# A change to a kernel

A Trainium2 kernel in raw Bass. Each change is traced through the code before it is run; then its result is given, and at the end why.

## The inputs

The reference program's inputs, by name, type and shape:

~~~text
x: float32 [12500, 256]
src: int32 [212500]
dst: int32 [212500]
edge_weight: float32 [212500]
L0_gnn_W: float32 [256, 256]
L0_gnn_b: float32 [256]
L0_ffn_gate_w: float32 [256, 8]
L0_ffn_gate_b: float32 [8]
L0_ffn_w1: float32 [8, 256, 1024]
L0_ffn_b1: float32 [8, 1024]
L0_ffn_w2: float32 [8, 1024, 256]
L0_ffn_b2: float32 [8, 256]
~~~

## The kernel

This version passes the check below. Parts that the changes do not touch are left out, as marked.

~~~python
from contextlib import ExitStack
import concourse.bass as bass
from concourse import mybir
P = 128
ALU = mybir.AluOpType
ACT = mybir.ActivationFunctionType
F32 = mybir.dt.float32
I32 = mybir.dt.int32
AX_X = mybir.AxisListType.X
QWIN = 32
TWIN = 96
CAPACITY_FACTOR = 1.25
# ... lines 13 to 15 left out
LN_TILES = 4
# ... lines 17 to 20 left out
ROW = 260
# ... lines 22 to 24 left out
PADS = 128
GWIN = 197
BIG = 1e5
POOL_LAG = 4
LAST_LAG = 2
ROWS_LAG = 5
# ... lines 31 to 36 stand in the diff
C_RANK, C_QROW, C_TIE, C_PMOD, C_PID, C_ALL = 456, 464, 472, 480, 481, 482
def capacity_of(tokens, experts):
    return max(1, -int(-CAPACITY_FACTOR * tokens // experts))
def layout_of(n, e, experts):
# ... lines 41 to 46 left out
    real = 3 * (edge_tiles // group) + sum(edge_tiles % group > k * third for k in range(3))
# ... lines 48 to 59 left out
def schedule_of(tiles, experts, tokens, real):
    thirds = 3 * tiles
    assert real == thirds - 1
    raw = 3 * RAW_GROUPS
    events = []
# ... lines 65 to 74 left out
    plan_at, after, ready = {}, {}, 0
# ... lines 76 to 80 left out
    assert ready == full
    done, queue, pending = set(), [], []
    def once(kind, v):
        if (kind, v) not in done:
            done.add((kind, v))
            events.append((kind, v))
    def plan(v, t):
        events.append(("plan", v))
        queue.append((v, t))
    moments = scaled = 0
    for t in range(-2, real - 1):
        if t >= 0:
            events.append(("mm", t))
        if t == thirds - 3:
            events.append(("gnn", c))
        if 0 <= t + 1 < raw:
            events.append(("rn", t + 1))
        if t + 2 < raw:
            events.append(("raw", t + 2))
        if 0 <= t < raw:
            events.append(("turn", t))
            events.append(("add", t))
        if moments < batches and (t + 2) * batches >= moments * (raw - 6):
            events.append(("ln", moments))
            moments += 1
        if scaled < moments - 1 or (scaled < batches and moments == batches):
            events.append(("lm", scaled))
            scaled += 1
        if 0 <= t - FLAG_AT < CHECKS:
            events.append(("check", t - FLAG_AT))
        if t < raw:
# ... lines 112 to 123 stand in the diff
            events.append(("ra", stage[3]))
        if stage[1] is not None:
            events += [("x2", stage[1]), ("st", stage[1])]
        if t == thirds - 3:
            events += [("x2", c), ("st", c)]
        part = None
        if pending:
            part = pending.pop(0)
            events.append(part)
        if stage[3] is not None:
            events.append(("rk", stage[3]))
        if stage[2] is not None:
            events.append(("lg", stage[2]))
        if not pending and queue and queue[0][1] + HOLD <= t + 1:
            v, _ = queue.pop(0)
            pending += [("l1", v), ("l2", v)]
        coming = pending[0][1] if pending and pending[0][0] == "l1" else None
        if coming is not None:
            once("hl", coming)
            once("hn", coming)
        if stage[1] is not None:
            events.append(("nn", stage[1]))
        if t == thirds - 3:
            events.append(("nn", c))
        events.append(("turn", t))
        events.append(("add", t))
        if part and part[0] == "l1":
            events.append(("th", part[1]))
        if part and part[0] == "l2":
            events.append(("z", part[1]))
        if stage[0] is not None:
            events.append(("gnn", stage[0]))
        if t == thirds - 3:
            events.append(("rb", c - 1))
        for v in plan_at.get(t, ()):
            plan(v, t)
        if coming is not None:
            once("tf", coming)
    def rest():
        if not pending and queue:
            v, _ = queue.pop(0)
            pending.extend([("l1", v), ("l2", v)])
        if pending:
# ... lines 167 to 176 left out
            events.append((kind, v))
            if kind == "l2":
                events.append(("z", v))
    for v in plan_at.get(real - 1, ()):
        plan(v, real - 1)
    assert not pending
    first, second = queue[0][0], queue[1][0]
    events += [("mm", real - 1), ("tn", c)]
    once("hl", first)
    once("hn", first)
    events += [("turn", real - 1), ("add", real - 1), ("lg", c)]
    once("tf", first)
    events += [("gnn", a), ("gnn", b), ("ra", c), ("x2", a), ("x2", b), ("rk", c), ("st", a), ("st", b), ("nn", a),
               ("nn", b), ("rb", c), ("l1", first), ("tn", a), ("tn", b), ("th", first)]
    for v in plan_at.get(real, ()):
# ... lines 192 to 198 left out
    events.append(("pads",))
    planned = full
    def plan_last():
        nonlocal planned
        if planned < visits:
            plan(planned, None)
            done.add(("hl", planned))
# ... lines 206 to 212 left out
    order, seen, first, second, rows = [], set(), [], [], []
    for event in events:
        order.append(event)
        seen.add(event)
        if event[0] == "plan":
            first.append(event[1])
            second.append(event[1])
            if event[1] >= full:
                rows.append(event[1])
        for kind, waiting, last in (("wa", first, "l1"), ("wb", second, "z")):
            for v in list(waiting):
                if v < 2 or (last, v - 2) in seen:
                    order.append((kind, v))
                    seen.add((kind, v))
                    waiting.remove(v)
        for v in list(rows):
            if ("wb", max(v - 2, full - 1)) in seen and ("hl", full - 1) in seen and ("pads",) in seen:
# ... lines 230 to 235 stand in the diff
    return dict(events=order, full=full, visits=visits, batches=batches, after=after, turned=turned,
                pending=pending)
def gnn_moe_kernel(nc, x, src_t, dst_t, w_t, w_gnn, b_gnn, gate_w, gate_b, wfirst, wsecond, consts, pads, out,
                   sizes, F):
    N, D = x.shape
    E8 = gate_w.shape[2]
# ... lines 242 to 244 left out
    NT, G, SUBS, NC, QUEUE, QUARTERS, REAL = (sizes[q] for q in (
        "tiles", "group", "subs", "columns", "queue", "quarters", "real"))
    T = 3 * NT
    COLS = NT * G
    OFF = [0, SUBS[0], SUBS[0] + SUBS[1]]
    QOFF = [[OFF[q] + sum(QUARTERS[q][:h]) for h in range(4)] for q in range(3)]
    LAST_ROWS = N - (NT - 1) * P
    CAP = capacity_of(N, E8)
    WINDOWS = NC // GWIN
    RAW = 3 * RAW_GROUPS
    PLAN = schedule_of(NT, E8, N, REAL)
    EVENTS, V, FULL, BATCHES, AFTER, TURNED, PENDING = (PLAN[q] for q in (
        "events", "visits", "full", "batches", "after", "turned", "pending"))
    OWN = {v: min(v, NT - 1) for v in range(V)}
    SEEN0 = E8 * QUEUE + P
    ROWS = SEEN0 + PADS
    W1 = KD * F + FC
    W2 = FC * D + D
    assert max(V - NT, 0) * D + (V - FULL) * ROW <= RING * SUBS[0] * D
# ... lines 264 to 269 stand in the diff
        def sem(name):
            return ctx.enter_context(nc.semaphore(name))
        aggT = sb("aggT", [P, NC, KD])
        src_sb = sb("src_sb", [P, COLS], I32)
# ... lines 274 to 279 left out
        ones = sb("ones", [P, P])
# ... lines 281 to 285 left out
        gw_sb = sb("gw_sb", [P, KD, E8])
        gb_sb = sb("gb_sb", [P, E8])
        ints = sb("ints", [33, max(4 * V, T)], I32)
        plan_i, base_i = ints[0:1, 0:4 * V], ints[32:33, 0:T]
        offs = sb("offs", [P, NT, 3])
        shift = sb("shift", [P, 2, TWIN])
        pairs = sb("pairs", [P, 2, D])
        xrow = sb("xrow", [P, XBUFS, ROW])
        hrow = sb("hrow", [P, D])
        hTs = sb("hTs", [P, KD, P])
        st6 = sb("st6", [P, 2, 6])
        mv = sb("mv", [P, 2, 2])
# ... lines 298 to 303 stand in the diff
        pl = sb("pl", [1, 4 * E8])
        pad_i = sb("pad_i", [1, E8], I32)
        hin = sb("hin", [P, HBUFS, ROW])
# ... lines 307 to 311 left out
        flag_i = sb("flag_i", [1, 2], I32)
        flag_bc = sb("flag_bc", [P, 1])
        ps = ctx.enter_context(nc.psum_tensor("ps", [P, 8, 512], F32))
        X2, TR, IN, H, Y = 2, 3, 4, 5, 7
        ident = cst[:, C_IDENT:C_IDENT + P]
        tri = cst[:, C_TRI:C_TRI + P]
        iota = cst[:, C_IOTA:C_IOTA + 200]
        rank8 = cst[:, C_RANK:C_RANK + E8]
        qrow = cst[:, C_QROW:C_QROW + E8]
# ... lines 321 to 331 left out
        def hps(c):
            return ps[:, H + c // HALF, (c % HALF) * P:(c % HALF + 1) * P]
# ... lines 334 to 352 left out
        dst_i = space[:, at:at + COLS].bitcast(I32)
        at += COLS
        firsts = space[:, at:at + 12 * NT].rearrange("p (q h g) -> p q h g", q=3, h=4)
        at += 12 * NT
# ... lines 357 to 363 left out
        g_col = space[:, at + 2 * G:at + 3 * G].bitcast(I32)
        assert at + 3 * G <= 2 * (W1 + W2) and G * GWIN <= LN_BUFS * LN_TILES * D
        g_hot = space[:, 0:G * GWIN].rearrange("p (j c) -> p j c", c=GWIN)
        s_const, s_dst, s_wgt, s_memset, s_zero, s_pre, s_prepe, s_flag = (
            sem(q) for q in ("s_const", "s_dst", "s_wgt", "s_memset", "s_zero", "s_pre", "s_prepe", "s_flag"))
        s_src = [sem(f"s_src{u}") for u in range(2)]
        s_gate = sem("s_gate")
        s_dlink, s_general = sem("s_dlink"), sem("s_general")
        s_lnx = [sem(f"s_lnx{u}") for u in range(LN_BUFS)]
        s_lnst = [sem(f"s_lnst{u}") for u in range(LN_BUFS)]
        s_lnmv, s_lnsd, s_lnsc, s_lny = sem("s_lnmv"), sem("s_lnsd"), sem("s_lnsc"), sem("s_lny")
        s_msg = [sem(f"s_msg{u}") for u in range(RING)]
        s_rawmv, s_rawsd, s_rawsc, s_norm = sem("s_rawmv"), sem("s_rawsd"), sem("s_rawsc"), sem("s_norm")
        s_onehot, s_shift = sem("s_onehot"), sem("s_shift")
        s_mm = [sem(f"s_mm{u}") for u in range(RING)]
        s_pair, s_turned, s_added = sem("s_pair"), sem("s_turned"), sem("s_added")
        s_xt = [sem(f"s_xt{u}") for u in range(XBUFS)]
        s_n1, s_x2, s_mv, s_sd, s_stat, s_h, s_tr, s_hTs, s_log, s_ls, s_exp, s_choice, s_rank, s_route = (
            sem(q) for q in ("s_n1", "s_x2", "s_mv", "s_sd", "s_stat", "s_h", "s_tr", "s_hTs", "s_log", "s_ls", "s_exp", "s_choice",
# ... lines 383 to 388 stand in the diff
        s_w1 = [sem(f"s_w1_{b}") for b in range(2)]
        s_w2 = [sem(f"s_w2_{b}") for b in range(2)]
        s_hf, s_ft, s_hTf, s_l1, s_relu, s_l2, s_z, s_out = (
            sem(q) for q in ("s_hf", "s_ft", "s_hTf", "s_l1", "s_relu", "s_l2", "s_z", "s_out"))
        s_hid, s_hidt = sem("s_hid"), sem("s_hidt")
        s_redo, s_redope = sem("s_redo"), sem("s_redope")
        g_col_s, g_msg, g_onehot, g_mm, g_dve = (sem(q) for q in ("g_col", "g_msg", "g_onehot", "g_mm", "g_dve"))
        r_in, r_act, r_pe, r_dve, r_out, r_go = (
            sem(q) for q in ("r_in", "r_act", "r_pe", "r_dve", "r_out", "r_go"))
        s_held = {q: sem("s_held_" + q) for q in ("sp", "act", "pe", "dve", "pool")}
        def hold(eng, name, semaphore, value):
            eng.wait_ge(semaphore, value)
            if not isinstance(value, int):
                eng.sem_inc(s_held[name], 1)
        class Links:
            def __init__(self, eng, semaphore):
                self.eng, self.semaphore, self.n = eng, semaphore, 0
            def mark(self, instruction):
                instruction.then_inc(self.semaphore, 1)
                self.n += 1
            def wait(self):
                self.eng.wait_ge(self.semaphore, self.n)
            def __call__(self, instruction):
                self.mark(instruction)
                self.wait()
        def own(n):
            return 1 if n == NT - 1 else 0
        def x2_bank(n):
            return 0 if own(n) else X2
        def tr_bank(n):
            return 1 if own(n) else TR
        def normed_rows(n):
            return pairs[:, 0, :] if own(n) else hrow[:, :]
        def turned_rows(n):
            return pairs[:, 1, :].rearrange("p (k t) -> p k t", k=KD) if own(n) else hTs[:, :, :]
        def rows_of(n):
            return LAST_ROWS if n == NT - 1 else P
# ... lines 426 to 428 left out
        def arrived(t):
            return 16 * sum(SUBS[k % 3] for k in range(t % RING, t + 1, RING))
# ... lines 431 to 438 left out
        def ln_count(b, u):
            return 16 * sum(ln_parts(k) for k in range(u, b + 1, LN_BUFS))
        def ln_dram_rows(array, b, t):
            first = b * P * LN_TILES
            if b < BATCHES - 1:
                return array[first:first + P * LN_TILES, :].rearrange("(p t) d -> p t d", t=LN_TILES)
            return array[first + t * P:first + t * P + ln_rows(b, t), :]
        def ln_sbuf_rows(b, t):
            if b < BATCHES - 1:
                return ln_buf(b % LN_BUFS)
            return ln_buf(b % LN_BUFS)[0:ln_rows(b, t), t, :]
        def all_normed(eng):
# ... lines 451 to 457 stand in the diff
        def weights_used(v):
            return 16 * (v // 2 + 1)
# ... lines 460 to 462 left out
        def _(sp):
# ... lines 464 to 473 left out
                for t in range(ln_parts(b)):
                    sp.dma_start(ln_sbuf_rows(b, t), ln_dram_rows(x, b, t)).then_inc(s_lnx[u], 16)
# ... lines 476 to 482 stand in the diff
            for dst, source in ((wg_sb[:, :, :], w_gnn), (gw_sb[:, :, :], gate_w),
# ... lines 484 to 489 stand in the diff
            load_x(0)
            load_x(1)
            sp.wait_ge(s_flag, 1)
            all_normed(sp)
            def planned(v, which, most):
                return sp.snap(nc.values_load(
                    plan_i[0:1, 4 * v + which:4 * v + which + 1], engines=[mybir.EngineType.SP], min_val=0,
                    max_val=most, skip_runtime_bounds_check_because="the plan picks one of the queues"))
            def rows(v):
                sp.wait_ge(s_plan, v + 1)
                row = planned(v, 1, ROWS - P)
                if v < FULL:
                    scattered_to(sp, AFTER[v])
# ... lines 503 to 509 stand in the diff
                    sp.wait_ge(s_z, v + 1 - HBUFS)
                sp.dma_start(rows_at(v), hbuf[bass.ds(row, P), :]).then_inc(rows_sem(v), 16)
            chosen = {}
            def weights1(v):
                sp.wait_ge(s_plan, v + 1)
                expert, keep = chosen[v] = planned(v, 0, E8 - 1), planned(v, 2, 1)
                if v >= 2:
                    sp.wait_ge(s_relu, 2 * (v - 1))
                sp.dma_start(wsl[:, v % 2, 0:W1], wfirst[bass.ds(expert, 1)].rearrange("e p c -> p (e c)"),
                             cond=keep < 1).then_inc(s_w1[v % 2], 16)
            def weights2(v):
                expert, keep = chosen.pop(v)
                if v >= 2:
# ... lines 523 to 530 stand in the diff
                        skip_runtime_bounds_check_because="a queue's end lies in its part of the buffer"))
                    sp.dma_start(hbuf[bass.ds(row, PADS), :], pads).then_inc(s_pads, 16)
# ... lines 533 to 538 stand in the diff
                    weights1(key[0])
                elif kind == "wb":
                    weights2(key[0])
                elif kind == "pads":
# ... lines 543 to 545 left out
            redo = sp.value_load(flag_i[0:1, 1:2], min_val=0, max_val=1)
            with sp.If(redo >= 1):
                with sp.Fori(0, V) as v:
                    expert = sp.value_load(plan_i[0:1, bass.ds(v * 4, 1)], min_val=0, max_val=E8 - 1)
                    expert = sp.snap(expert)
                    hold(sp, "sp", r_go, v + 1)
                    for to, source in ((wsl[:, 0, 0:W1], wfirst), (wsl[:, 0, W1:W1 + W2], wsecond)):
                        sp.dma_start(to, source[bass.ds(expert, 1)].rearrange("e p c -> p (e c)")).then_inc(r_in, 16)
                    row = sp.snap(sp.value_load(plan_i[0:1, bass.ds(v * 4 + 1, 1)], min_val=0, max_val=ROWS - P))
                    sp.dma_start(hin[:, 0, :], hbuf[bass.ds(row, P), :]).then_inc(r_in, 16)
                sp.wait_ge(r_go, V + 1)
            with sp.Else():
                sp.sem_inc(s_held["sp"], 1)
        @block.gpsimd
        def _(pool):
            def gather(t):
# ... lines 562 to 568 left out
                for j in range(SUBS[q]):
# ... lines 570 to 572 left out
                    pool.indirect_dma_start(
                        out=msg[:, m + j, :], out_offset=None, in_=x if t < RAW else ln_dram,
                        in_offset=bass.IndirectOffsetOnAxis(ap=src_sb[:, col:col + 1], axis=0)).then_inc(s_msg[u], 16)
            def general():
                all_normed(pool)
                pool.wait_ge(s_flag, 1)
                fast = pool.value_load(flag_i[0:1, 0:1], min_val=0, max_val=1)
                with pool.If(fast < 1):
                    with pool.Fori(0, NT) as g:
                        hold(pool, "pool", g_col_s, g + 1)
                        for j in range(G):
                            pool.indirect_dma_start(
                                out=msg[:, j, :], out_offset=None, in_=ln_dram,
                                in_offset=bass.IndirectOffsetOnAxis(ap=g_col[:, j:j + 1], axis=0)).then_inc(g_msg, 16)
                    pool.wait_ge(s_general, 1)
                with pool.Else():
                    pool.sem_inc(s_held["pool"], 1)
# ... lines 590 to 599 stand in the diff
            def output(v):
                pool.wait_ge(s_z, v + 1)
                pool.indirect_dma_start(
                    out=out, out_offset=bass.IndirectOffsetOnAxis(ap=ids[:, v:v + 1], axis=0),
                    in_=result(v), in_offset=None, bounds_check=N - 1, oob_is_err=False).then_inc(s_out, 16)
            routed, now = {}, 0
            for kind, *key in EVENTS:
                if kind == "mm":
                    now = key[0]
                elif kind == "rb":
                    lag = POOL_LAG if key[0] < NT - 5 else LAST_LAG
                    routed.setdefault(min(now + lag, REAL - 1), []).append(key[0])
            for t in range(REAL):
                if t == RAW:
# ... lines 614 to 620 stand in the diff
                for _ in range(ahead):
                    output(stored)
                    stored += 1
# ... lines 624 to 626 left out
            for k, v in enumerate(range(stored, V)):
# ... lines 628 to 632 left out
            redo = pool.value_load(flag_i[0:1, 1:2], min_val=0, max_val=1)
            with pool.If(redo >= 1):
                pool.sem_inc(r_go, 1)
                with pool.Fori(0, V) as v:
                    hold(pool, "pool", r_dve, v * LINKS_REDO + LINKS_REDO)
                    pool.indirect_dma_start(
                        out=out, out_offset=bass.IndirectOffsetOnAxis(ap=slot_i[:, 0:1], axis=0),
                        in_=tbuf[:, :], in_offset=None, bounds_check=N - 1, oob_is_err=False).then_inc(r_out, 16)
# ... lines 641 to 645 left out
        def _(act):
# ... lines 647 to 660 left out
            def node_root(n):
                act.wait_ge(s_mv, n + 1)
                root(sd[:, own(n):own(n) + 1], mv[:, own(n), 1:2]).then_inc(s_sd, 1)
# ... lines 664 to 675 left out
            def normalize_messages(t):
                g, q, u, m = third(t)
                act.wait_ge(s_rawsc, t + 1)
                for j in range(SUBS[q]):
                    row = msg[:, m + j, :]
                    last = nc.scalar.activation(row, row, ACT.Identity, bias=raw_small[:, t % 2, j, 9:10],
                                                scale=raw_small[:, t % 2, j, 8:9])
                last.then_inc(s_norm, 1)
            def pair_out(t):
                g, q, u, m = third(t)
                act.wait_ge(s_mm[u], summed(t))
                nc.scalar.copy(pairs[:, t % 2, :], ps[:, t % 2, 0:D]).then_inc(s_pair, 1)
            def node_norm(n):
                act.wait_ge(s_stat, n + 1)
                row = xrow[:, n % XBUFS, :]
                nc.scalar.activation(normed_rows(n), row[:, 0:D], ACT.Identity, bias=row[:, X_NMR:X_NMR + 1],
                                     scale=row[:, X_RSTD:X_RSTD + 1]).then_inc(s_h, 1)
            def node_out(n):
                act.wait_ge(s_tr, n + 1)
                nc.scalar.copy(turned_rows(n), ps[:, tr_bank(n), 0:D].rearrange("p (k t) -> p k t", k=KD)).then_inc(s_hTs, 1)
            def exponent(n):
# ... lines 697 to 702 stand in the diff
                    act.wait_ge(s_ft, v)
                row = rows_at(v)
                nc.scalar.activation(hf[:, :], row[:, 0:D], ACT.Identity, bias=row[:, X_NMR:X_NMR + 1],
                                     scale=row[:, X_RSTD:X_RSTD + 1]).then_inc(s_hf, 1)
            def expert_in(v):
                act.wait_ge(s_ft, v + 1)
                nc.scalar.copy(hTf[:, :, :], ps[:, IN, 0:D].rearrange("p (k t) -> p k t", k=KD)).then_inc(s_hTf, 1)
            def layer_rows(v):
                for half in range(2):
                    act.wait_ge(s_l1, 2 * v + half + 1)
                    nc.scalar.copy(hid_rows[:, half, :], ps[:, H + half, :]).then_inc(s_hid, 1)
# ... lines 714 to 720 left out
            for kind, *key in EVENTS:
# ... lines 722 to 733 left out
                elif kind == "nn":
                    node_norm(key[0])
                elif kind == "tn":
# ... lines 737 to 742 stand in the diff
                    expert_in(key[0])
                elif kind == "l1" and key[0] < TURNED:
                    layer_rows(key[0])
# ... lines 746 to 748 left out
            redo = act.value_load(flag_i[0:1, 1:2], min_val=0, max_val=1)
            with act.If(redo >= 1):
                with act.Fori(0, V) as v:
# ... lines 752 to 755 left out
                    nc.scalar.copy(hTf[:, :, :], ps[:, IN, 0:D].rearrange("p (k t) -> p k t", k=KD)).then_inc(r_act, 1)
# ... lines 757 to 763 left out
        def _(pe):
            pe.wait_ge(s_memset, 1)
            pe.wait_ge(s_pre, 1)
            for q in range(3):
                for h in range(4):
                    start = QOFF[q][h]
                    last = nc.tensor.matmul(ps[:, H + q, h * NT:(h + 1) * NT], ones[0:1, :],
                                            rel[0:1, start:start + (NT - 1) * G + 1:G], start=True, stop=True)
                last.then_inc(s_prepe, 1)
            def check_turn():
                pe.wait_ge(s_const, 16)
                pe.wait_ge(s_pre, 2)
                nc.tensor.transpose(ps[0:1, TR, 0:P], chk[:, 0:1], ident).then_inc(s_prepe, 1)
# ... lines 777 to 780 left out
            def aggregate(t):
# ... lines 782 to 790 left out
                for i in range(QUARTERS[q][0]):
                    for h in range(4):
                        if i < QUARTERS[q][h]:
                            j = m + QOFF[q][h] - OFF[q] + i
                            last = nc.tensor.matmul(ps[h * QWIN:(h + 1) * QWIN, t % 2, 0:D], onehot[:, j, :],
# ... lines 796 to 798 left out
            def turn(t):
                pe.wait_ge(s_pair, t + 1)
                pe.wait_ge(s_shift, t + 1)
                for k in range(KD):
                    last = nc.tensor.matmul(ps[:, t % 2, D + k * TWIN:D + (k + 1) * TWIN],
# ... lines 804 to 806 left out
            def general():
                pe.wait_ge(s_flag, 1)
                fast = pe.value_load(flag_i[0:1, 0:1], min_val=0, max_val=1)
                with pe.If(fast < 1):
                    pe.wait_ge(s_added, RAW)
                    with pe.Fori(0, NT) as g:
                        hold(pe, "pe", g_msg, g * (16 * G) + 16 * G)
                        with pe.Fori(0, WINDOWS) as w:
                            hold(pe, "pe", g_onehot, g * WINDOWS + w + 1)
                            for k in range(KD):
                                for j in range(G):
                                    last = nc.tensor.matmul(ps[:, 0, k * GWIN:(k + 1) * GWIN],
                                                            msg[:, j, k * P:(k + 1) * P], g_hot[:, j, :],
                                                            start=j == 0, stop=j == G - 1)
                            last.then_inc(g_mm, 1)
                    pe.wait_ge(s_general, 1)
                with pe.Else():
# ... lines 824 to 830 stand in the diff
                for k in range(KD):
                    last = nc.tensor.matmul(ps[:, x2_bank(n), 0:D], aggT[:, n * P:(n + 1) * P, k], wg_sb[:, k, :],
                                            start=k == 0, stop=k == KD - 1)
                last.then_inc(s_n1, 1)
            def turn_node(n):
                pe.wait_ge(s_h, n + 1)
                if own(n):
                    pe.wait_ge(s_added, REAL)
                elif n:
                    pe.wait_ge(s_route, n)
                for k in range(KD):
                    last = nc.tensor.transpose(ps[:, tr_bank(n), k * P:(k + 1) * P],
                                               normed_rows(n)[:, k * P:(k + 1) * P], ident)
                last.then_inc(s_tr, 1)
            def logits(n):
                pe.wait_ge(s_hTs, n + 1)
                for k in range(KD):
                    last = nc.tensor.matmul(ps[:, tr_bank(n), D:D + E8], turned_rows(n)[:, k, :], gw_sb[:, k, :],
                                            start=k == 0, stop=k == KD - 1)
                last.then_inc(s_log, 1)
            def ranks(n):
                r = rows_of(n)
                pe.wait_ge(s_choice, n + 1)
# ... lines 854 to 861 stand in the diff
                    last = nc.tensor.transpose(ps[:, IN, k * P:(k + 1) * P], hf[:, k * P:(k + 1) * P], ident)
                last.then_inc(s_ft, 1)
            def layer1_rows(v):
                pe.wait_ge(s_hTf, v + 1)
                pe.wait_ge(s_w1[v % 2], weights_used(v))
                for half in range(2):
                    for k in range(KD):
                        last = nc.tensor.matmul(ps[:, H + half, :], hTf[:, k, :],
                                                w1_at(v % 2)[:, k, half * HALF * P:(half + 1) * HALF * P],
# ... lines 871 to 888 left out
            def layer2(v):
# ... lines 890 to 892 left out
                for c in range(FC):
                    if c % HALF == 0:
                        pe.wait_ge(s_relu, 2 * v + c // HALF + 1)
                    last = nc.tensor.matmul(ps[:, Y, 0:D], hmid[:, c, :], w2_at(v % 2)[:, c, :],
                                            start=c == 0, stop=c == FC - 1)
                last.then_inc(s_l2, 1)
            for kind, *key in EVENTS:
# ... lines 900 to 911 left out
                elif kind == "tn":
                    turn_node(key[0])
                elif kind == "lg":
# ... lines 915 to 920 stand in the diff
                    layer1_rows(key[0])
                elif kind == "th":
                    turn_layer(key[0])
# ... lines 924 to 928 left out
            nc.tensor.transpose(ps[0:1, TR, 0:P], tbuf[:, 0:1], ident).then_inc(s_redope, 1)
            pe.wait_ge(s_redo, 2)
            redo = pe.value_load(flag_i[0:1, 1:2], min_val=0, max_val=1)
            with pe.If(redo >= 1):
                with pe.Fori(0, V) as v:
                    hold(pe, "pe", r_act, v * 3 + 1)
                    for k in range(KD):
                        last = nc.tensor.transpose(ps[:, IN, k * P:(k + 1) * P], hf[:, k * P:(k + 1) * P], ident)
# ... lines 937 to 944 left out
                    for c in range(FC):
                        last = nc.tensor.matmul(ps[:, Y, 0:D], hmid[:, c, :], w2_at(0)[:, c, :],
# ... lines 947 to 951 left out
        def _(dve):
# ... lines 953 to 972 left out
            link.wait()
# ... lines 974 to 987 left out
            link.wait()
# ... lines 989 to 1021 left out
            def scales(small, done):
                link(dve.reciprocal(small[:, :, 8], small[:, :, 8]))
                dve.scalar_tensor_tensor(out=small[:, :, 9], in0=small[:, :, 6], scalar=-1.0, in1=small[:, :, 8],
                                         op0=ALU.mult, op1=ALU.mult).then_inc(done, 1)
# ... lines 1026 to 1031 left out
            def batch_moments(b):
# ... lines 1033 to 1037 left out
                link.wait()
# ... lines 1039 to 1042 left out
            def message_moments(t):
# ... lines 1044 to 1050 left out
                link.wait()
# ... lines 1052 to 1075 left out
            def add(t):
                if t % 3 == 0:
                    _, loaded = nc.values_load_multi_w_load_instructions(
                        base_i[:, t:t + 3], engines=[mybir.EngineType.DVE], min_val=0, max_val=N - 1,
                        skip_runtime_bounds_check_because="the first target of a third is a node")
                    targets.update((t + i, value) for i, value in enumerate(loaded))
                first = targets.pop(t)
                dve.wait_ge(s_turned, t + 1)
                if t == 0:
                    dve.wait_ge(s_zero, 1)
                    link.wait()
# ... lines 1087 to 1089 left out
                dve.tensor_tensor(columns, columns, ps[:, t % 2, D:D + KD * TWIN].rearrange("p (k c) -> p k c", k=KD),
                                  ALU.add).then_inc(s_added, 1)
            def general():
                fast = dve.value_load(flag_i[0:1, 0:1], min_val=0, max_val=1)
                with dve.If(fast < 1):
# ... lines 1095 to 1098 left out
                    with dve.Fori(0, NT) as g:
                        start = g * (4 + 4 * WINDOWS) + 1
                        dve.tensor_copy(g_col, src_sb[:, bass.ds(g * G, G)]).then_inc(g_dve, 1)
                        dve.tensor_copy(g_at, dst_i[:, bass.ds(g * G, G)]).then_inc(g_dve, 1)
                        dve.tensor_copy(g_w, wgt[:, bass.ds(g * G, G)]).then_inc(g_dve, 1)
                        hold(dve, "dve", g_dve, start + 3)
                        dve.sem_inc(g_col_s, 1)
                        with dve.Fori(0, WINDOWS) as w:
                            step = start + 3 + w * 4
                            dve.tensor_tensor(g_hot, iota[:, 0:GWIN].unsqueeze(1).to_broadcast([P, G, GWIN]),
                                              g_at.unsqueeze(2).to_broadcast([P, G, GWIN]), ALU.is_equal
                                              ).then_inc(g_dve, 1)
                            hold(dve, "dve", g_dve, step + 1)
                            dve.tensor_tensor(g_hot, g_hot, g_w.unsqueeze(2).to_broadcast([P, G, GWIN]), ALU.mult
# ... lines 1113 to 1116 left out
                            columns = aggT[:, bass.ds(w * GWIN, GWIN), :].rearrange("p c k -> p k c")
                            dve.tensor_tensor(columns, columns, ps[:, 0, 0:KD * GWIN].rearrange(
                                "p (k c) -> p k c", k=KD), ALU.add).then_inc(g_dve, 1)
                            dve.tensor_scalar(g_at, g_at, -float(GWIN), None, ALU.add).then_inc(g_dve, 1)
# ... lines 1121 to 1127 left out
                link(dve.tensor_scalar(rest, rest, flag_bc[:, 0:1], None, ALU.mult))
            def node(n):
                r = rows_of(n)
# ... lines 1131 to 1137 stand in the diff
                dve.wait_ge(s_x2, n + 1)
                link(dve.bn_stats(st6[:, own(n), :], row[:, 0:D]))
                dve.bn_aggr(mv[:, own(n), :], st6[:, own(n), :]).then_inc(s_mv, 1)
                link.mark(dve.tensor_scalar(row[:, X_ID:X_ID + 1], pid, float(n * P), None, ALU.add))
            def node_scale(n):
                row = xrow[:, n % XBUFS, :]
                dve.wait_ge(s_sd, n + 1)
                link(dve.reciprocal(row[:, X_RSTD:X_RSTD + 1], sd[:, own(n):own(n) + 1]))
                dve.scalar_tensor_tensor(out=row[:, X_NMR:X_NMR + 1], in0=mv[:, own(n), 0:1], scalar=-1.0,
                                         in1=row[:, X_RSTD:X_RSTD + 1], op0=ALU.mult, op1=ALU.mult
                                         ).then_inc(s_stat, 1)
            def eights(n):
                return (rt[:, own(n), j * E8:(j + 1) * E8] for j in (0, 1, 3, 4, 5))
            def scalars(n):
                return (sc[:, own(n), j:j + 1] for j in range(5))
            def choose(n):
                l8, ls, choice, eqr, p8 = eights(n)
                top, sums, best, rank, scale = scalars(n)
                dve.wait_ge(s_log, n + 1)
                link(dve.tensor_tensor(l8, ps[:, tr_bank(n), D:D + E8], gb_sb[:, :], ALU.add))
                link(dve.tensor_reduce(top, l8, AX_X, ALU.max))
# ... lines 1159 to 1170 stand in the diff
                                                   accum_out=rank))
                dve.wait_ge(s_exp, n + 1)
# ... lines 1173 to 1178 stand in the diff
                dve.tensor_tensor(pad_i[0:1, :], seen[0:1, :], qrow[0:1, :], ALU.add).then_inc(s_padrow, 1)
            def plan(v):
                avail, score, tmp = (pl[0:1, j * E8:(j + 1) * E8] for j in range(3))
                most, enough = pl[0:1, 3 * E8:3 * E8 + 1], pl[0:1, 3 * E8 + 1:3 * E8 + 2]
                picks = pl[0:1, 3 * E8 + 2:3 * E8 + 5]
                hot, before = hots[0:1, v % 3, :], hots[0:1, (v + 1) % 3, :]
                link.wait()
                link(dve.tensor_tensor(avail, seen[0:1, :], state[0:1, 0:E8], ALU.subtract))
                link(dve.scalar_tensor_tensor(out=tmp, in0=avail, scalar=float(P) if v < FULL else 1.0, in1=before,
                                              op0=ALU.is_ge, op1=ALU.mult))
                link(dve.scalar_tensor_tensor(out=score, in0=tmp, scalar=BIG, in1=avail, op0=ALU.mult, op1=ALU.add))
                link(dve.tensor_reduce(most, score, AX_X, ALU.max))
                link.mark(dve.tensor_scalar(enough, most, 1.0, None, ALU.is_ge))
                link(dve.tensor_scalar(hot, score, most, None, ALU.is_equal))
                link.mark(dve.scalar_tensor_tensor(out=tmp, in0=hot, scalar=enough, in1=state[0:1, E8:2 * E8],
                                                   op0=ALU.mult, op1=ALU.mult, accum_out=picks[:, 1:2]))
                link.mark(dve.scalar_tensor_tensor(out=avail, in0=hot, scalar=1.0, in1=iota[0:1, 0:E8], op0=ALU.mult,
                                                   op1=ALU.mult, accum_out=picks[:, 0:1]))
                link(dve.scalar_tensor_tensor(out=score, in0=hot, scalar=1.0, in1=before, op0=ALU.mult,
                                              op1=ALU.mult, accum_out=picks[:, 2:3]))
                both = state[0:1, :].rearrange("p (a e) -> p a e", a=2)
                link.mark(dve.scalar_tensor_tensor(out=both, in0=hot.unsqueeze(1).to_broadcast([1, 2, E8]),
                                                   scalar=float(P), in1=both, op0=ALU.mult, op1=ALU.add))
                dve.tensor_copy(plan_i[0:1, 4 * v:4 * v + 3], picks).then_inc(s_plan, 1)
            def combine(v):
                row = rows_at(v)
                dve.wait_ge(s_l2, v + 1)
                link.mark(dve.tensor_copy(ids[:, v:v + 1], row[:, X_ID:X_ID + 1]))
                link(dve.tensor_tensor(tbuf[:, :], ps[:, Y, 0:D], b2_at(v % 2), ALU.add))
                dve.scalar_tensor_tensor(out=result(v), in0=tbuf[:, :], scalar=row[:, X_GAIN:X_GAIN + 1],
# ... lines 1209 to 1269 left out
            with dve.If(redo >= 1):
                with dve.Fori(0, V) as v:
                    hold(dve, "dve", r_in, v * 48 + 48)
                    hold(dve, "dve", r_pe, v * 3 + 3)
                    y, row = tbuf[:, :], hin[:, 0, :]
# ... lines 1275 to 1293 left out
def kernel(**inputs):
# ... lines 1295 to 1298 left out
    N, D = x.shape
# ... lines 1300 to 1311 left out
    consts[:, C_TRI:C_TRI + P] = np.triu(np.ones((P, P)), 1)
# ... lines 1313 to 1318 left out
    pads = np.zeros((PADS, ROW), np.float32)
    pads[:, X_ID] = NOBODY
# ... lines 1321 to 1328 left out
    arrays = dict(
        x=x, src_t=by_tile(inputs["src"], 0), dst_t=by_tile(inputs["dst"], N - 1),
        w_t=by_tile(inputs["edge_weight"], 0),
        w_gnn=rows(np.asarray(inputs["L0_gnn_W"]).T), b_gnn=np.asarray(inputs["L0_gnn_b"]).reshape(1, D),
        gate_w=rows(inputs["L0_ffn_gate_w"]), gate_b=np.asarray(inputs["L0_ffn_gate_b"]).reshape(1, experts),
# ... lines 1334 to 1340 stand in the diff
    gnn_moe_kernel(nc, *args.values(), out, z, F)
    r = run_bass_kernel_spmd(nc, [{f"in_{name}": a for name, a in arrays.items()}], core_ids=[0])
    return r.results[0]["out_x"]
~~~

## The check

Each version is built for the chip and then run in the instruction-level simulator with its race detector on. The run must end, and the outputs must be finite and agree with the reference within bounds. A version can fail by a data race, a semaphore race, a deadlock, NaN or inf, wrong values, a read of memory that it has not written, or a refusal by the build. The simulator fills memory that was never written with NaN and refuses most reads of bytes that still belong to an earlier tile.

## Change 1, to the kernel above

~~~diff
--- before.py
+++ after.py
@@ -31,6 +31,8 @@
 XBUFS = 4
 HBUFS = 3
 FLAG_AT = 6
+BOUNCES = 2
+ENDS = 4
 CHECKS = 8
 DVE_ZERO = 11000
 C_IDENT, C_TRI, C_IOTA = 0, 128, 256
@@ -112,12 +114,16 @@
             if t == raw - 1:
                 events.append(("general",))
             continue
-        stage = [starts.get(t - s) for s in range(5)]
+        stage = [starts.get(t - s) for s in range(7)]
         for v, at in queue:
             if at + ROWS_LAG <= t:
                 once("hl", v)
         if stage[4] is not None and stage[4] != c - 1:
             events.append(("rb", stage[4]))
+        if stage[6] is not None and stage[6] < c - 1:
+            events.append(("cp", stage[6]))
+        if stage[5] is not None and stage[5] < c - 1:
+            events.append(("pm", stage[5]))
         if stage[2] is not None:
             events.append(("tn", stage[2]))
         if stage[3] is not None:
@@ -230,6 +236,7 @@
                 order.append(("hl", v))
                 rows.remove(v)
     assert not first and not second and not rows
+    assert [n for kind, *n in order if kind == "cp"] == [[n] for n in range(c - 1)]
     turned = sum(kind == "th" for kind, *_ in order)
     closing = order.index(("mm", real - 1))
     pending = min(v for i, (kind, v) in enumerate((e + (0,))[:2] for e in order) if kind == "z" and i > closing)
@@ -264,6 +271,9 @@
     assert V <= RAW_GROUPS * G and D == 2 * P and E8 == 8 and LAST_ROWS > 0 and NC * KD >= NT * D and V - NT <= G
     ln_dram = nc.dram_tensor("normed", (N, D), F32).ap()
     hbuf = nc.dram_tensor("rows_by_expert", (ROWS, ROW), F32).ap()
+    tiles_by_expert = nc.dram_tensor("tiles_by_expert", (BOUNCES * 2 * P, ROW), F32).ap()
+    COPIED = NT - 4
+    GATES = 16 * (5 + BOUNCES)
     with ExitStack() as ctx:
         def sb(name, shape, dt=F32):
             return ctx.enter_context(nc.sbuf_tensor(name, shape, dt))
@@ -298,6 +308,9 @@
         rt = sb("rt", [P, 2, 6 * E8])
         sc = sb("sc", [P, 2, 8])
         slot_i = sb("slot_i", [P, XBUFS], I32)
+        perm = sb("perm", [P, P])
+        srow = sb("srow", [P, ROW])
+        ends_i = sb("ends_i", [1, ENDS, 2 * E8], I32)
         seen = sb("seen", [P, E8])
         state = sb("state", [1, 2 * E8])
         hots = sb("hots", [1, 3, E8])
@@ -383,6 +396,7 @@
                              "s_rank", "s_route"))
         s_scat = [sem(f"s_scat{u}") for u in range(2)]
         s_padrow, s_pads = sem("s_padrow"), sem("s_pads")
+        s_moved, s_sorted, s_bounce = sem("s_moved"), sem("s_sorted"), sem("s_bounce")
         s_plan = sem("s_plan")
         s_hin = [sem(f"s_hin{b}") for b in range(HBUFS)]
         s_last = [sem(f"s_last{b}") for b in range(V - FULL)]
@@ -451,7 +465,7 @@
             for u in range(LN_BUFS):
                 eng.wait_ge(s_lnst[u], ln_count(BATCHES - 1, u))
         def scattered(eng, n):
-            eng.wait_ge(s_scat[n % 2], 16 * (n // 2 + 1))
+            eng.wait_ge(s_scat[n % 2], sum(16 * E8 if k < COPIED else 16 for k in range(n % 2, n + 1, 2)))
         def scattered_to(eng, n):
             scattered(eng, n - 1)
             scattered(eng, n)
@@ -476,7 +490,7 @@
             def load_x(n):
                 r = rows_of(n)
                 if n >= XBUFS:
-                    scattered(sp, n - XBUFS)
+                    sp.wait_ge(s_moved, n - XBUFS + 1)
                 sp.dma_start(xrow[0:r, n % XBUFS, 0:D], x[n * P:n * P + r, :]).then_inc(s_xt[n % XBUFS], 16)
             for b in range(LN_BUFS):
                 load_batch(b)
@@ -484,6 +498,8 @@
                                 (bg_sb[:, :], b_gnn.partition_broadcast(P)),
                                 (gb_sb[:, :], gate_b.partition_broadcast(P)), (hbuf[0:P, :], pads[0:P, :])):
                 sp.dma_start(dst, source).then_inc(s_gate, 16)
+            for b in range(BOUNCES):
+                sp.dma_start(tiles_by_expert[(2 * b + 1) * P:(2 * b + 2) * P, :], pads).then_inc(s_gate, 16)
             for b in range(LN_BUFS, BATCHES):
                 load_batch(b)
             sp.wait_ge(s_memset, 1)
@@ -503,7 +519,7 @@
                 else:
                     scattered_to(sp, NT - 1)
                     sp.wait_ge(s_pads, 16 * E8)
-                    sp.wait_ge(s_gate, 80)
+                    sp.wait_ge(s_gate, GATES)
                 if v >= FULL:
                     sp.wait_ge(s_n1, NT)
                 elif v >= HBUFS:
@@ -523,8 +539,21 @@
                     sp.wait_ge(s_z, v - 1)
                 sp.dma_start(wsl[:, v % 2, W1:W1 + W2], wsecond[bass.ds(expert, 1)].rearrange("e p c -> p (e c)"),
                              cond=keep < 1).then_inc(s_w2[v % 2], 16)
+            def copy_rows(n):
+                sp.wait_ge(s_route, n + 1)
+                ends, starts = (nc.values_load_multi_w_load_instructions(
+                    ends_i[0:1, n % ENDS, half * E8:(half + 1) * E8], engines=[mybir.EngineType.SP], min_val=0,
+                    max_val=most, skip_runtime_bounds_check_because="ends of queues and starts of runs lie in their buffers"
+                    )[1] for half, most in enumerate((ROWS - P, (2 * BOUNCES - 1) * P)))
+                if n:
+                    scattered(sp, n - 1)
+                sp.wait_ge(s_bounce, 16 * (n + 1))
+                for e in range(E8):
+                    sp.dma_start(hbuf[bass.ds(ends[e], P), :], tiles_by_expert[bass.ds(starts[e], P), :]
+                                 ).then_inc(s_scat[n % 2], 16)
             def pad_queues():
                 sp.wait_ge(s_padrow, 1)
+                scattered(sp, COPIED - 1)
                 for e in range(E8):
                     row = sp.snap(nc.values_load(
                         pad_i[0:1, e:e + 1], engines=[mybir.EngineType.SP], min_val=0, max_val=ROWS - PADS,
@@ -533,6 +562,8 @@
             for kind, *key in EVENTS:
                 if kind == "rb" and key[0] + 2 < NT:
                     load_x(key[0] + 2)
+                elif kind == "cp":
+                    copy_rows(key[0])
                 elif kind == "hl":
                     rows(key[0])
                 elif kind == "wa":
@@ -590,10 +621,7 @@
             def scatter(n):
                 r = rows_of(n)
                 pool.wait_ge(s_route, n + 1)
-                if n == 0:
-                    pool.wait_ge(s_gate, 80)
-                if n >= 2:
-                    scattered(pool, n - 2)
+                scattered(pool, n - 2 if n > COPIED else n - 1)
                 pool.indirect_dma_start(
                     out=hbuf, out_offset=bass.IndirectOffsetOnAxis(ap=slot_i[0:r, n % XBUFS:n % XBUFS + 1], axis=0),
                     in_=xrow[0:r, n % XBUFS, :], in_offset=None).then_inc(s_scat[n % 2], 16)
@@ -614,7 +642,7 @@
                     general()
                 gather(t)
                 for n in routed.get(t, ()):
-                    if n < NT - 3:
+                    if COPIED <= n < NT - 3:
                         scatter(n)
             stored = 0
             for ahead, n in ((4, NT - 3), (4, NT - 2), (0, NT - 1)):
@@ -697,6 +725,17 @@
                 act.wait_ge(s_ls, n + 1)
                 nc.scalar.activation(rt[:, own(n), 2 * E8:3 * E8], rt[:, own(n), E8:2 * E8], ACT.Exp,
                                      accum_out=sc[:, own(n), 1:2]).then_inc(s_exp, 1)
+            def tile_rows(n):
+                act.wait_ge(s_moved, n + 1)
+                if n:
+                    act.wait_ge(s_bounce, 16 * n)
+                nc.scalar.copy(srow[:, 0:D], ps[:, X2, D:2 * D])
+                nc.scalar.copy(srow[:, D:ROW], ps[:, IN, D:ROW]).then_inc(s_sorted, 1)
+                act.wait_ge(s_sorted, n + 1)
+                if n >= BOUNCES:
+                    scattered(act, n - BOUNCES)
+                first = n % BOUNCES * 2 * P
+                act.dma_start(tiles_by_expert[first:first + P, :], srow[:, :]).then_inc(s_bounce, 16)
             def expert_norm(v):
                 act.wait_ge(rows_sem(v), rows_used(v))
                 if v:
@@ -737,6 +776,8 @@
                     node_out(key[0])
                 elif kind == "ra":
                     exponent(key[0])
+                elif kind == "pm":
+                    tile_rows(key[0])
                 elif kind == "hn":
                     expert_norm(key[0])
                 elif kind == "tf":
@@ -824,7 +865,7 @@
                     pe.sem_inc(s_held["pe"], 1)
             def gnn(n):
                 if n == 0:
-                    pe.wait_ge(s_gate, 80)
+                    pe.wait_ge(s_gate, GATES)
                 pe.wait_ge(s_added, min(3 * (n + 2), REAL))
                 if n and not own(n):
                     pe.wait_ge(s_x2, n)
@@ -854,8 +895,19 @@
                 choice = rt[0:r, own(n), 3 * E8:4 * E8]
                 bank = ps[:, tr_bank(n), :]
                 nc.tensor.matmul(bank[:, D + E8:D + 2 * E8], tri[0:r, :], choice, start=True, stop=True)
+                if n < COPIED:
+                    nc.tensor.matmul(bank[:, D + 3 * E8:D + 4 * E8], ones[0:r, :], rt[0:r, own(n), 4 * E8:5 * E8],
+                                     start=True, stop=True)
                 nc.tensor.matmul(bank[:, D + 2 * E8:D + 3 * E8], ones[0:r, :], choice, start=True, stop=True
                                  ).then_inc(s_rank, 1)
+            def move_rows(n):
+                pe.wait_ge(s_route, n + 1)
+                if n:
+                    pe.wait_ge(s_sorted, n)
+                row = xrow[:, n % XBUFS, :]
+                nc.tensor.matmul(ps[:, X2, D:2 * D], perm[:, :], row[:, 0:D], start=True, stop=True)
+                nc.tensor.matmul(ps[:, IN, D:ROW], perm[:, :], row[:, D:ROW], start=True, stop=True
+                                 ).then_inc(s_moved, 1)
             def turn_rows(v):
                 pe.wait_ge(s_hf, v + 1)
                 for k in range(KD):
@@ -915,6 +967,8 @@
                     logits(key[0])
                 elif kind == "rk":
                     ranks(key[0])
+                elif kind == "pm":
+                    move_rows(key[0])
                 elif kind == "tf":
                     turn_rows(key[0])
                 elif kind == "l1" and key[0] < TURNED:
@@ -1131,7 +1185,7 @@
                 row = xrow[:, n % XBUFS, :]
                 dve.wait_ge(s_xt[n % XBUFS], 16 * (n // XBUFS + 1))
                 if n == 0:
-                    dve.wait_ge(s_gate, 80)
+                    dve.wait_ge(s_gate, GATES)
                 link(dve.tensor_tensor(row[:, 0:D], row[:, 0:D], bg_sb[:, :], ALU.add))
                 dve.wait_ge(s_n1, n + 1)
                 dve.tensor_tensor(row[:, 0:D], ps[:, x2_bank(n), 0:D], row[:, 0:D], ALU.add).then_inc(s_x2, 1)
@@ -1159,12 +1213,25 @@
                 dve.tensor_scalar(ls, l8, top, None, ALU.subtract).then_inc(s_ls, 1)
                 link(dve.scalar_tensor_tensor(out=eqr, in0=l8, scalar=top, in1=rank8, op0=ALU.is_equal, op1=ALU.mult))
                 link(dve.tensor_reduce(best, eqr, AX_X, ALU.max))
+                if n < COPIED:
+                    link.mark(dve.tensor_scalar(eqr, rank8, best, None, ALU.is_lt))
                 dve.tensor_scalar(choice, rank8, best, None, ALU.is_equal).then_inc(s_choice, 1)
             def route(n):
                 l8, ls, choice, eqr, p8 = eights(n)
                 top, sums, best, rank, scale = scalars(n)
                 row = xrow[:, n % XBUFS, :]
                 dve.wait_ge(s_rank, n + 1)
+                bank = ps[:, tr_bank(n), :]
+                if n < COPIED:
+                    inner, start = sc[:, 0, 5:6], sc[:, 0, 6:7]
+                    link.mark(dve.tensor_tensor(ends_i[0:1, n % ENDS, 0:E8], seen[0:1, :], qrow[0:1, :], ALU.add))
+                    link.mark(dve.tensor_scalar(ends_i[0:1, n % ENDS, E8:2 * E8], bank[0:1, D + 3 * E8:D + 4 * E8],
+                                                float(n % BOUNCES * 2 * P), None, ALU.add))
+                    link.mark(dve.scalar_tensor_tensor(out=l8, in0=bank[:, D + 3 * E8:D + 4 * E8], scalar=1.0,
+                                                       in1=choice, op0=ALU.mult, op1=ALU.mult, accum_out=start))
+                    link.mark(dve.scalar_tensor_tensor(out=eqr, in0=bank[:, D + E8:D + 2 * E8], scalar=1.0,
+                                                       in1=choice, op0=ALU.mult, op1=ALU.mult, accum_out=inner))
+                    link.wait()
                 link.mark(dve.tensor_tensor(p8, ps[:, tr_bank(n), D + E8:D + 2 * E8], seen[:, :], ALU.add))
                 link(dve.tensor_tensor(seen[:, :], seen[:, :], ps[:, tr_bank(n), D + 2 * E8:D + 3 * E8], ALU.add))
                 link.mark(dve.scalar_tensor_tensor(out=p8, in0=p8, scalar=1.0, in1=choice, op0=ALU.mult, op1=ALU.mult,
@@ -1173,6 +1240,10 @@
                 link(dve.reciprocal(scale, sums))
                 link.mark(dve.scalar_tensor_tensor(out=row[:, X_GAIN:X_GAIN + 1], in0=rank, scalar=float(CAP + SEEN0),
                                                    in1=scale, op0=ALU.is_lt, op1=ALU.mult))
+                if n < COPIED:
+                    dve.tensor_scalar(perm[:, :], iota[:, 0:P], start, inner, ALU.subtract, ALU.is_equal
+                                      ).then_inc(s_route, 1)
+                    return
                 dve.scalar_tensor_tensor(out=slot_i[:, n % XBUFS:n % XBUFS + 1], in0=best, scalar=-float(QUEUE), in1=rank,
                                          op0=ALU.mult, op1=ALU.add).then_inc(s_route, 1)
             def pad_rows():
@@ -1334,7 +1405,7 @@
         wfirst=np.ascontiguousarray(np.concatenate([w1, b1], axis=2)),
         wsecond=np.ascontiguousarray(np.concatenate([w2, b2], axis=2)), consts=consts, pads=pads,
     )
-    nc = bacc.Bacc("TRN2", target_bir_lowering=False, num_devices=1)
+    nc = bacc.Bacc("TRN2", target_bir_lowering=False, num_devices=1, dynamic_dma_scratch_size=8192)
     args = {name: nc.dram_tensor(f"in_{name}", a.shape, mybir.dt.from_np(a.dtype), kind="ExternalInput").ap()
             for name, a in arrays.items()}
     out = nc.dram_tensor("out_x", (N, D), F32, kind="ExternalOutput").ap()
~~~

### Trace

1. Hunks, in order.
- Constants `BOUNCES = 2`, `ENDS = 4`.
- Schedule: `stage` grows to 7; `cp` at stage 6, `pm` at stage 5, both for tiles below `c - 1`, placed after `rb`; an assert on the `cp` list.
- DRAM `tiles_by_expert` (512 rows), `COPIED = NT - 4`, `GATES = 112`.
- SBUF `perm`, `srow`, `ends_i`; semaphores `s_moved`, `s_sorted`, `s_bounce`.
- `scattered` counts 128 per copied tile, 16 otherwise.
- `load_x` waits on `s_moved` instead of `scattered`.
- Two pad DMAs on `s_gate`; three waits go from 80 to `GATES`.
- SP `copy_rows`; `pad_queues` waits on `scattered(sp, COPIED - 1)`.
- Pool `scatter` only for `n >= COPIED`, with a changed wait.
- ACT `tile_rows` reads banks `X2`, `IN`; PE `ranks` gains a matmul in `TR`; PE `move_rows` writes banks `X2`, `IN`.
- DVE `choose` rewrites `eqr`; `route` writes `ends_i`, `sc[:, 0, 5:7]`, `perm`.
- DMA scratch set to 8192.

2. Counts and space. `s_gate` had five DMAs (80) and gains two: 16 × 7 = 112 = `GATES`. With `E8 = 8`, `scattered(0)` = 128, `scattered(1)` = 128, `scattered(2)` = 256. New SBUF is 512 + 1040 + 256 = 1808 bytes per partition, against a scratch set to 8192. The total cannot be formed, since allocations are left out. The definition of `c` is also left out; `copy_rows` and `scattered` agree only if `c - 1 = COPIED`, that is `c = NT - 3`, which fits the tail names `c`, `a`, `b` for three tiles.

3. Event order for one tile n with start s: `gnn` at s, `x2/st/nn` at s+1, `tn/lg` at s+2, `ra/rk` at s+3, `rb` at s+4, `pm` at s+5, `cp` at s+6. `load_x(n + 2)` is issued at `rb n`, and the `rb` lines carry one tile each. With three thirds per tile (`min(3 * (n + 2), REAL)`), starts are taken as three steps apart; the lines that build `starts` are left out. Then step s+3 opens with no `x2`, step s+4 holds `rb n` and `x2 (n+1)`, and step s+5 holds `pm n`, `tn (n+1)`, `lg (n+1)`.

4. Is `perm` overwritten early? DVE writes it in `route(n+1)` after `dve.wait_ge(s_rank, n + 1)` for that tile, that is after PE's `ranks(n+1)`. PE issues `move_rows(n)` before `ranks(n+1)`. The Trainium skill, page PSUM — Partial Sum Buffer, states that matmuls start and complete in program order, so the read of `perm` is over. The first read is covered by `pe.wait_ge(s_route, n + 1)`.

5. Values of `perm`. `eqr = rank8 < best` marks experts on one side of the chosen one; the `ones` matmul sums it to run starts per expert. `start` and `inner` are per-row sums, and `(iota - start) == inner` puts row p at column start + inner. As the stationary operand, `perm[k, m]` sends row k to output row m. The `link.mark` on `eqr` is followed by the `choice` write that raises `s_choice`; PE waits only on `s_choice`, which a later instruction on the same in-order queue raises. That is a plausible order, not a direct wait. The direction of `rank8` is in lines left out.

6. `srow` and the bounce. ACT waits `s_bounce >= 16 * n` before overwriting `srow`, so DMA n−1 has landed, and only one DMA is in flight on `s_bounce`. `act.wait_ge(s_sorted, n + 1)` stands between the copies and the DMA. Slot n % 2 is reused after `scattered(act, n - BOUNCES)`. Tile 1 reads from row at most 256 + 128 = 384, up to row 511, inside the tensor. The pad halves were counted on `s_gate`, which PE and DVE wait for at tile 0, ahead of `s_route`. `copy_rows(n)` waits `scattered(sp, n - 1)`, so overlapping 128-row copies into one queue come in tile order, and the eight DMAs on `s_scat[n % 2]` are waited for as a full sum.

7. `load_x(n)` waits `s_moved >= n - 3`: tile 4 reuses slot 0 after `move_rows(0)`. The last, n = NT − 1, needs NT − 4 = `COPIED` moves, which exist. DVE's reads of that slot precede `s_route`, which `move_rows` waited for.

8. Bank `X2`, PE against DVE. `move_rows(n)` writes `ps[:, X2, D:2 * D]`, all 128 partitions. DVE `node(n+1)` reads `ps[:, x2_bank(n), 0:D]` of bank 2 and raises `s_x2`. In step s+4 DVE runs `route(n)` first, raising `s_route`, then `node(n+1)`. Is PE's write held until that read ends? `move_rows` waits only on `s_route >= n + 1` and `s_sorted >= n`. The `s_x2` wait is in `gnn`, and `gnn(n+1)` waited for `s_x2 >= n + 1`, which is tile n's read. The wait on `s_h` that would imply tile n+1's read sits in `turn_node(n+1)`, after `pm n`.

9. A transitive order is the remaining chance. PE in step s+4 runs `turn(t)`, which waits `s_pair` from ACT's `pair_out`. In the event list `nn (n+1)` comes before `turn`; if ACT runs `pair_out` at `turn`, it follows `node_norm(n+1)`, which waits `s_stat`, raised after `node(n+1)`. PE then reaches `pm n` after DVE's read. This closes step 8 under that dispatch; ACT's dispatch lines are left out.

10. Bank `X2` and `IN`, ACT against PE. `tile_rows(n)` reads `ps[:, X2, D:2 * D]` and `ps[:, IN, D:ROW]` in step s+5. In the same step and the next PE goes on to `tn`, a layer part, `lg`, `turn`, then `gnn(n+2)`, which writes bank 2, and possibly `tf`, which writes `ps[:, IN, 0:D]`. Neither waits on `s_sorted`. But `logits(n+1)` waits `s_hTs >= n + 2`, raised by ACT `node_out(n+1)`, which follows `tile_rows(n)` in ACT's queue (`pm` precedes `tn`). So both later writes come after the copies.

11. Bank `IN`, PE write against ACT's earlier read. A `tf v` closes a step: PE `turn_rows(v)` raises `s_ft`, and ACT `expert_in(v)` reads `ps[:, IN, 0:D]`. If that step is s+4, PE next runs `mm`, then `move_rows(n)`, whose second matmul writes `ps[:, IN, D:ROW]`. The wait that covers `expert_in(v)` is `pe.wait_ge(s_hTf, v + 1)` in `layer1_rows(v)`, which comes after `pm` in step s+5. `s_route >= n + 1` was raised early in s+4, and `s_sorted >= n` three steps earlier. `mm` comes before ACT's next `pair_out`, so `s_pair` of step s+4 predates `expert_in`. No printed line orders the two. The same skill page states that two engines on one bank and quadrant collide even at disjoint columns. `coming` is set when `pending` refills, every two steps while visits are queued; against a three-step tile period, some `tf` can fall on an s+4 step.

12. Deadlock check. ACT's `scattered(act, n - 2)` needs `cp (n-2)`, issued five steps earlier, which needs `s_route` and `s_bounce` of tile n−2 and the landed copies of tile n−3. Pool's `scatter(COPIED)` waits on `cp (COPIED - 1)`; SP `rows(v)` waits on `scattered_to(sp, AFTER[v])`, and SP itself issues those copies, so an `hl` placed before its `cp` would block. `ROWS_LAG = 5` delays `hl` after its plan while `cp` trails `rb` by two steps, which suggests room; the lines fixing `AFTER` are left out.

13. Weighing. Counts, bounce buffers and `xrow` reuse close by printed waits. Step 11 shows a PE write and an ACT read in bank `IN` with no printed order, on disjoint columns and only where `tf` precedes `pm`. The waits of `aggregate` are left out. The forecast is a PSUM bank conflict on `IN`, with real room for a pass.

Verdict before the run: it fails with a data race (chance of passing: 45 in 100).

### Result

The version failed with a data race.

~~~text
PsumBankConflict: PSUM bank conflict (core 0): DVE READ(ps) and the earlier PE WRITE(ps) both use PSUM bank 2, partitions 0-31, and nothing orders them: the earlier instruction is PE instruction #368 and engine DVE is only synchronized with PE instructions through #361.
Prior Instruction I-26726 :  PE Matmult wait:S[s_route]>=1 out=[dt.float32@ps_set+1280:[[4096, 128], [1, 256]]] in=[dt.float32@xrow_set:[[1040, 128], [1, 256]], dt.float32@perm_set:[[128, 128], [1, 128]]] start_tensor_calc=True stop_tensor_calc=True tile_size=(128, 128) tile_position=(0, 0) 
Current Instruction I-36779 : DVE TensorTensor wait:S[s_n1]>=3 out=[dt.float32@xrow_set+520:[[1040, 128], [1, 256]]] in=[dt.float32@ps_set+1024:[[4096, 128], [1, 256]], dt.float32@xrow_set+520:[[1040, 128], [1, 256]]] op=AluOpType.add  update:S[s_x2]++1
~~~

## Trying a fix

The message names PE's first matmul of `move_rows(0)` (`s_route` >= 1, #368), which writes `ps` bank 2 at columns `D:2 * D`, and the DVE add of `node(2)` (`s_n1` >= 3), which reads columns `0:D` of that bank. `gnn(2)`, whose `s_n1` DVE waits for, therefore precedes the move, and `x2` of tile 2 follows it. Step 8 doubted this bank, but steps 3 and 9 took tiles as three steps apart; the left-out `starts` lines likely put them two apart here. The change's `pm` event stands before `x2`, and `move_rows` waits for no `s_x2`. The repair has to let every issued `gnn` be read before a move, and each move be copied before the next `gnn`. Bank `IN` has the same slip against `expert_in`, by step 11. Once bank `X2` is handed over in turn, the whole row fits there, so `IN` needs no sharing.

~~~diff
--- before.py
+++ after.py
@@ -123,6 +123,4 @@
         if stage[6] is not None and stage[6] < c - 1:
             events.append(("cp", stage[6]))
-        if stage[5] is not None and stage[5] < c - 1:
-            events.append(("pm", stage[5]))
         if stage[2] is not None:
             events.append(("tn", stage[2]))
@@ -133,4 +131,6 @@
         if t == thirds - 3:
             events += [("x2", c), ("st", c)]
+        if stage[5] is not None and stage[5] < c - 1:
+            events.append(("pm", stage[5]))
         part = None
         if pending:
@@ -730,6 +730,5 @@
                 if n:
                     act.wait_ge(s_bounce, 16 * n)
-                nc.scalar.copy(srow[:, 0:D], ps[:, X2, D:2 * D])
-                nc.scalar.copy(srow[:, D:ROW], ps[:, IN, D:ROW]).then_inc(s_sorted, 1)
+                nc.scalar.copy(srow[:, :], ps[:, X2, 0:ROW]).then_inc(s_sorted, 1)
                 act.wait_ge(s_sorted, n + 1)
                 if n >= BOUNCES:
@@ -864,5 +863,10 @@
                 with pe.Else():
                     pe.sem_inc(s_held["pe"], 1)
+            latest = {"x2": 0, "moved": 0}
             def gnn(n):
+                if not own(n):
+                    if latest["moved"]:
+                        pe.wait_ge(s_sorted, latest["moved"])
+                    latest["x2"] = n + 1
                 if n == 0:
                     pe.wait_ge(s_gate, GATES)
@@ -905,8 +909,8 @@
                 if n:
                     pe.wait_ge(s_sorted, n)
+                pe.wait_ge(s_x2, latest["x2"])
+                latest["moved"] = n + 1
                 row = xrow[:, n % XBUFS, :]
-                nc.tensor.matmul(ps[:, X2, D:2 * D], perm[:, :], row[:, 0:D], start=True, stop=True)
-                nc.tensor.matmul(ps[:, IN, D:ROW], perm[:, :], row[:, D:ROW], start=True, stop=True
-                                 ).then_inc(s_moved, 1)
+                nc.tensor.matmul(ps[:, X2, 0:ROW], perm[:, :], row, start=True, stop=True).then_inc(s_moved, 1)
             def turn_rows(v):
                 pe.wait_ge(s_hf, v + 1)
~~~

Bank `X2` now passes from `gnn` to DVE, to the move, to ACT and to the next `gnn`, each by a semaphore. `pm` follows both `x2` events, so PE waits only for earlier events, and it still precedes `rk`, which guards `perm`. The output takes 260 of 512 columns, and `IN` is left alone. The first stop came at tile 2, so a later fault in the copies, the pads or the left-out `AFTER` order may still show; a pass is more likely than not. Chance of passing: 72 in 100.

The patched version stopped with an error in the simulator.

~~~text
RuntimeError: Attempt to update semaphore #162 s_scat0 in software dma but it must start at 0 and instead its value is 6016
~~~

### A second try, on top of the first

The first fault is gone: the bank conflict is no longer reported, and a second one that it hid now shows. The message says that a software DMA updates `s_scat0`, which had to start at 0 but stands at 6016. `copy_rows` issues its DMAs from SP and raises `s_scat[n % 2]` by 16 × 8 = 128 for each tile; 6016 / 128 = 47 copied tiles of even number. Then `scatter(n)` for `n >= COPIED` raises the same semaphore from Pool, whose DMAs are software ones. The change's `then_inc` in `copy_rows` brought this about, and `s_scat1` has the same mixture. Copies and scatters need semaphores of their own, with `scattered` choosing by tile and counting each kind from zero. Giving the copies the new pair leaves Pool's semaphores at 0 until its first scatter.

~~~diff
--- before.py
+++ after.py
@@ -396,4 +396,5 @@
                              "s_rank", "s_route"))
         s_scat = [sem(f"s_scat{u}") for u in range(2)]
+        s_copied = [sem(f"s_copied{u}") for u in range(2)]
         s_padrow, s_pads = sem("s_padrow"), sem("s_pads")
         s_moved, s_sorted, s_bounce = sem("s_moved"), sem("s_sorted"), sem("s_bounce")
@@ -466,5 +467,8 @@
                 eng.wait_ge(s_lnst[u], ln_count(BATCHES - 1, u))
         def scattered(eng, n):
-            eng.wait_ge(s_scat[n % 2], sum(16 * E8 if k < COPIED else 16 for k in range(n % 2, n + 1, 2)))
+            if n < COPIED:
+                eng.wait_ge(s_copied[n % 2], 16 * E8 * (n // 2 + 1))
+            else:
+                eng.wait_ge(s_scat[n % 2], 16 * ((n - COPIED) // 2 + 1))
         def scattered_to(eng, n):
             scattered(eng, n - 1)
@@ -551,5 +555,5 @@
                 for e in range(E8):
                     sp.dma_start(hbuf[bass.ds(ends[e], P), :], tiles_by_expert[bass.ds(starts[e], P), :]
-                                 ).then_inc(s_scat[n % 2], 16)
+                                 ).then_inc(s_copied[n % 2], 16)
             def pad_queues():
                 sp.wait_ge(s_padrow, 1)
~~~

`s_scat` is now raised only by Pool and starts at 0. Older copies stay covered: each `copy_rows(n)` waits for tile n−1, and the first two Pool scatters wait for tile `COPIED - 1`. The run had reached Pool's first scatter, so all the copies had passed. Two more semaphores must fit, a left-out line might wait on `s_scat` directly, and the pads, the last rows and the final values are still untested; a pass is likely. Chance of passing: 77 in 100.

The patched version passed the check.

The run confirms both repairs together on this check. The first ran without the second and got past the bank conflict; the second was not tested alone, and no version was run on a chip. The patch cures both faults. The move now waits for `s_x2` and `gnn` for `s_sorted`, so their overlap in bank `X2` is given up; the change's copies stay. The first try's two-step spacing guesses at left-out lines. Its move of `pm` and the merging of the matmuls into `X2` were not tested apart from the waits.

## Why change 1 failed

The Trainium skill, page PSUM — Partial Sum Buffer, has the first rule: two engines on one bank and quadrant collide even at disjoint columns. Before the change, the printed writer of that bank was `gnn`, fenced by `pe.wait_ge(s_x2, n)` and `dve.wait_ge(s_n1, n + 1)`. A chip would be harmed when the two accesses overlap in time: status 1004 and wrong values read (not run).

The second fault has another rule, in its message and in the skill's page DMA: Bandwidth & Descriptors: a DMA semaphore is dedicated and must be 0 at its first DMA use. The simulator enforces the zero start for software DMAs, those issued from Pool. Before the change, the printed lines raised `s_scat` only in Pool's `scatter`, so it began at 0. What a chip would do with the mixture was not run.

The trace in hindsight. The outcome was reached by a wrong cause: step 11's conflict on `IN`, which no run shows; the patched version has no move or row copy there. Step 8 named the right lines and missing wait, but for `node(n+1)`; the reader is `node(2)` against `move_rows(0)`. Step 3 guessed from left-out lines that starts are "three steps apart"; `gnn(2)` precedes `pm 0`, so tile 2 starts at most four steps after tile 0, not six. Step 9's "This closes step 8" is false for the bank as a whole: tile 1's read is ordered, since `gnn(2)` waits `s_x2 >= 2` ahead of `move_rows(0)`, but the read of tile 2 stays unordered. Step 10's "then `gnn(n+2)`" is false for tile 0: `gnn(2)` comes before `move_rows(0)`. Its conclusion, step 8's placing of `node(n+1)` and `turn_node(n+1)`, step 4's order of `move_rows(n)` before `ranks(n+1)`, step 11's "three steps earlier" and step 12's "five steps earlier" all rest on the guessed spacing; step 9 also rested on left-out dispatch lines.

Steps 2 and 6 summed `s_scat` without asking which engines raise it. Step 13's "Counts, bounce buffers and `xrow` reuse close by printed waits" is therefore too strong for that semaphore: its sums fit the waits, but SP raises it before Pool's first use.

To carry over. When a change puts a new matmul output into spare columns of a PSUM bank and quadrant that another engine reads or writes, look for semaphore waits, direct or in a chain, that order it against every tile's access there, in both directions. Where the pipeline spacing is not printed, test more than one spacing before accepting an order that comes only through the event list. When DMAs move to another issuing engine, check who else raises their semaphore, and that the first Pool DMA to use a semaphore finds it at 0.
